# A change to a kernel

A Trainium2 kernel in raw Bass. Each change is traced through the code before it is run; then its result is given, and at the end why.

## The inputs

From the reference program:

~~~python
kernel_name = 'mk_audio_tower_d1_tok_audfeat512_r4_8bbcc0'
~~~

The reference program's inputs, by name, type and shape:

~~~text
x: float32 [8, 750, 128]
L0_tok_WQ: float32 [3, 128, 128]
L0_tok_WK: float32 [3, 128, 128]
L0_tok_WV: float32 [3, 128, 128]
L0_tok_BQ: float32 [128]
L0_tok_BK: float32 [128]
L0_tok_BV: float32 [128]
L0_attn_expand: float32 [128, 544]
L0_attn_project: float32 [256, 128]
L0_attn_position_bias_mult: float32 []
L0_ffn_router_w: float32 [64, 128]
L0_ffn_w1: float32 [512, 128]
L0_ffn_b1: float32 [512]
L0_ffn_w2: float32 [128, 512]
L0_ffn_b2: float32 [128]
~~~

## The kernel

This version passes the check below. Parts that the changes do not touch are left out, as marked.

~~~python
from contextlib import ExitStack
import concourse.bass as bass
from concourse import mybir
F32 = mybir.dt.float32
BF16 = mybir.dt.bfloat16
U32 = mybir.dt.uint32
ALU = mybir.AluOpType
ACT = mybir.ActivationFunctionType
AX = mybir.AxisListType
P = 128
B, LX = 8, 750
TAPS = 3
L = LX - TAPS + 1
NT = -(-L // P)
LP = NT * P
REST = L - (NT - 1) * P
HALF = L // 2
NH, DH = 8, 16
GH = 4
NG = NH // GH
KS = 6 * DH
KM = KS + 2
STEPS = NG * 2 * NT
LAG = 9
# ... lines 25 to 30 left out
QT = NT // 2
QL = QT * P
# ... lines 33 to 38 left out
def rows(t):
    return P if t < NT - 1 else REST
# ... lines 41 to 47 stand in the diff
        return ctx.enter_context(nc.psum_tensor(name, shape, dt))
    def sem(name):
        return ctx.enter_context(nc.semaphore(name))
# ... lines 51 to 60 left out
    parts = {n: sb("parts_" + n, [P, 3, LP], BF16) for n in "qk"}
# ... lines 62 to 72 left out
    ps_pv = psum("ps_pv", [P, 512], F32)
# ... lines 74 to 105 left out
    mx_turned = sem("b_mx_turned")
    mx_copied = sem("b_mx_copied")
# ... lines 108 to 115 stand in the diff
        return 4 * n - 2 + ("q", "k", "v0", "v1").index(which) + 1
    def bank_of(n, i):
        if n == 0:
            return ps_a[:, i, :] if i < 5 else ps_pv
# ... lines 120 to 124 left out
    def replicate_q(eng, n, u, t):
        eng.dma_start(q_rep[DH * t:DH * (t + 1), n % 2, u, :, :],
                      parts["q"][:, Q_PART[t], QL * u:QL * (u + 1)]).then_inc(q_rep_done[u], 16)
    def replicate_k(eng, n, g, t):
        eng.dma_start(k_rep[DH * t:DH * (t + 1), n % 2, GH * g:GH * (g + 1), :],
                      parts["k"][GH * DH * g:GH * DH * (g + 1), K_PART[t], :]).then_inc(k_rep_done[g], 16)
    def probs_step(it, s):
        cb, cs = (it, s - LAG) if s >= LAG else (it - 1, s + STEPS - LAG)
# ... lines 133 to 138 left out
    def _(sp):
# ... lines 140 to 176 left out
        for it in range(B):
# ... lines 178 to 209 left out
    def _(pool):
# ... lines 211 to 222 left out
        def first_third(i):
            w, cols, _ = first_piece(i)
            pool.wait_ge(p_mid, i + 1)
            pool.tensor_tensor(parts[w][:, 2, cols], qk_e[:, "qk".index(w), cols], parts[w][:, 1, cols], ALU.subtract).then_inc(p_split, 1)
# ... lines 227 to 244 left out
        for it in range(B):
# ... lines 246 to 285 left out
    def _(act):
# ... lines 287 to 295 left out
        def first_high(i):
            w, cols, _ = first_piece(i)
            act.wait_ge(z_copied, i + 1)
            act.copy(parts[w][:, 0, cols], qk_z[:, "qk".index(w), cols]).then_inc(p_hi, 1)
        def first_middle(i):
            w, cols, _ = first_piece(i)
# ... lines 302 to 385 left out
        for it in range(B + 1):
            if it in (1, B - 2):
                ahead["bias_exp"](act, it // (B - 2))
            for s in range(STEPS):
                c = probs_step(it, s)
                for j in range(GH):
                    if c and (it < B or j % 2 == 0):
                        cb, cs = c
# ... lines 394 to 405 left out
    def _(dve):
# ... lines 407 to 422 left out
        def first_residue(i):
            w, cols, _ = first_piece(i)
# ... lines 425 to 427 left out
        def copy_qk(n, i):
# ... lines 429 to 434 left out
            dve.tensor_scalar(qk_z[:, w, cols], bank_of(n, i)[:, 0:HALF], b_col["qk"[w]][:, 0:1], None, ALU.add).then_inc(z_copied, 1)
        def copy_v(n, r):
# ... lines 437 to 440 left out
            dve.tensor_tensor(v_z[:, t].rearrange("p (n d) -> p n d", d=P),
                              bank_of(n, 4 + r)[:, 0:nt * P].rearrange("p (n d) -> p n d", d=P),
                              bv_row[:, :].unsqueeze(1).broadcast_to([P, nt, P]), ALU.add).then_inc(z_copied, 1)
# ... lines 444 to 447 left out
        def elu_v(n, r):
            t, nt = slice(4 * r * P, (4, NT)[r] * P), (4, 2)[r]
            dve.wait_ge(z_negd, passed(n, f"v{r}"))
            if n > 1:
                dve.wait_ge(pv_done, (n - 1) * STEPS)
# ... lines 453 to 466 stand in the diff
            if m > 0:
# ... lines 468 to 473 left out
        def row_max(it, s, c):
# ... lines 475 to 477 left out
            if c < 2:
                col += c * QT
                dve.tensor_reduce(neg_max[0:rows(t), 0, col:col + 1], ps_a[0:rows(t), c, :], AX.X, ALU.max, negate=True).then_inc(sc_max, 1)
# ... lines 481 to 484 left out
        def between(it, s, c):
            n, at = it + 1, (s, c)
            if n < B:
                if at == (0, 0):
                    copy_qk(n, 1)
                if it > 0 and at in ((3, 1), (6, 0)):
                    copy_qk(n, 2 + (s - 3) // 3)
                if at in ((11, 0), (12, 0)):
                    copy_v(n, ((11, 0), (12, 0)).index(at))
                if it > 0 and at == (2, 2):
                    elu_qk(n, "q")
                if it > 0 and at == (10, 0):
                    elu_qk(n, "k")
                if at in ((15, 2), (18, 0)):
                    elu_v(n, ((15, 2), (18, 0)).index(at))
            if at == (21, 1) and n + 1 < B:
                copy_qk(n + 1, 0)
            if at == (1, 0) and it > 0:
                maxima(it - 1, 3)
            if at in ((6, 0), (12, 1), (18, 0)):
                maxima(it, s // 6 - 1)
# ... lines 506 to 512 stand in the diff
                elu_qk(n, "qk"[(s - 9) // 2])
            if it > 1 and at in ((19, 0), (20, 0), (20, 1), (22, 0)):
                part = ((19, 0), (20, 0), (20, 1), (22, 0)).index(at)
                if part == 0:
                    for done in spread_done:
                        dve.wait_ge(done, SPREAD * (it - 1))
                ahead["statistics"](dve, it - 2, plain_wait, part)
            if it == 1 and at == (13, 0):
                ahead["bias_sigmoid"](dve, 0)
            if it == B - 2 and at in ((13, 0), (14, 0), (15, 0)):
                ahead["normalise"](dve, 0, 2 * (s - 13), 2 * (s - 13) + 2)
            if it == B - 1 and at == (3, 1):
                ahead["repeat_weights"](dve)
            if 2 <= it <= 5 and at in ((13, 0), (15, 0)):
                ahead["bias_sigmoid"](dve, 2 * it - 3 + s // 15)
        def last(s):
            if s == 0:
                maxima(B - 1, 3)
            if s in (0, 1):
                ahead["row_max"](dve, first_bank(2 * s), 0, 2 * s)
                ahead["row_max"](dve, first_bank(2 * s + 1), 0, 2 * s + 1)
            if s in (2, 3):
                ahead["row_max"](dve, first_bank(s + 2), 0, s + 2)
            if s == 3:
# ... lines 537 to 544 stand in the diff
                        dve.wait_ge(done, SPREAD * (B - 1))
                ahead["statistics"](dve, B - 2, plain_wait, s - 6)
# ... lines 547 to 554 left out
        for it in range(B):
# ... lines 556 to 562 left out
    def _(pe):
        held = []
        def take(reader, value):
            if held:
                pe.wait_ge(*held.pop())
            held.append((reader, value))
            return ps_misc
# ... lines 570 to 652 left out
        def turn_maxima(mb, k):
            m = mb * QUARTERS + k
            bank = take(mx_copied, m + 1)
# ... lines 656 to 672 left out
        for _ in range(9):
# ... lines 674 to 689 left out
        def apply_group(it, s):
            p = s - LAG - 3
            cb, cs = (it, p) if p >= 0 else (it - 1, p + STEPS)
# ... lines 693 to 741 left out
        def last_step(s, c):
# ... lines 743 to 760 left out
            if s == 5:
                ahead["turn_max"](pe, take(ahead["S"]["y_maxT"], 1), 0)
        for it in range(B):
            for s in range(0, STEPS, 3):
                three_steps(it, s)
        for s in range(11):
            last_step(s, probs_step(B, s))
QK = 16
E2 = 256
NE, CAP = 64, 128
FFN = 512
# ... lines 772 to 775 left out
def gated_ahead(nc, ctx, hall, expand, project, pos_mult, router_T, w1_T, b1, w2_T, b2):
    def sb(name, shape, dt):
        return ctx.enter_context(nc.sbuf_tensor(name, shape, dt))
    def sem(name):
        return ctx.enter_context(nc.semaphore(name))
    expand_sb = sb("expand_sb", [P, 2 * QK + 2 * E2], F32)
    qk_w = sb("qk_w", [P, 2, 6, QK], F32)
# ... lines 783 to 799 left out
    take_out = sb("take_out", [KS, 2, 2], F32)
# ... lines 801 to 808 left out
    nx2T = sb("nx2T", [P, LP], F32)
# ... lines 810 to 816 stand in the diff
    loaded = sem("g_loaded")
    made = sem("g_made")
    by_term = sem("g_by_term")
# ... lines 820 to 828 stand in the diff
    first_qk = sem("g_first_qk")
    first_z = sem("g_first_z")
    first_split = sem("g_first_split")
    def scale(n, which, t=None):
        return rs_all[:, bass.ds((n * 3 + which) * NT + (t or 0), NT if t is None else 1)]
    def load(sp):
        for dst, src in ((expand_sb[:, :], expand), (project_sb[:, :, :], project.rearrange("(a p) n -> p a n", a=2)),
                         (router_sb[:, :], router_T), (w1_sb[:, :], w1_T), (w2_sb[:, :, :], w2_T.rearrange("(f p) n -> p f n", f=NF)),
                         (b1_col[:, :], b1), (b2_row[:, :], bass.AP(tensor=b2.tensor, offset=0, ap=[[0, P], [1, P]]))):
            sp.dma_start(dst, src).then_inc(loaded, 16)
    def load_mult(sp):
        sp.dma_start(mult_col[:, :], bass.AP(tensor=pos_mult.tensor, offset=0, ap=[[0, P], [1, 1]])).then_inc(mult_loaded, 16)
    def distances(pool):
        count = [0]
        def step(ins):
            count[0] += 1
            ins.then_inc(dist_made, 1)
            pool.wait_ge(dist_made, count[0])
# ... lines 847 to 853 left out
    def constants(pool):
        count = [0]
        def step(ins):
            count[0] += 1
            ins.then_inc(made, 1)
            pool.wait_ge(made, count[0])
        def select(t, op, fill, base, per_partition, per_column):
            step(pool.affine_select(out=t, in_=t, compare_op=op, fill=fill, base=base,
                                    pattern=[[per_column, t.shape[-1]]], channel_multiplier=per_partition))
# ... lines 863 to 871 left out
        step(pool.memset(ones_bf[:, :], 1.0))
        step(pool.memset(take_out[:, :, :], 0.0))
        for n, which, edges in ((0, 0, ((3, -1.0),)), (0, 1, ((5, -1.0),)),
# ... lines 875 to 883 stand in the diff
    def bias_exp(act, k):
# ... lines 885 to 889 left out
    def bias_sigmoid(dve, k):
# ... lines 891 to 893 left out
        else:
            cols = slice(L * (k - 1) // PIECES, L * k // PIECES)
            dve.reciprocal(bias_fac[:, cols], bias_fac[:, cols]).then_inc(biased, 1)
    def repeat_weights(dve):
# ... lines 898 to 903 stand in the diff
                dve.bn_stats(st2[:, t, :], hall[:, bass.ds(n * LP + t * P, P)]).then_inc(S["x_stat"], 1)
        if part in (None, 3):
            wait_apart(dve, S["x_pool"], n * 8 + 8)
            wait_apart(dve, S["x_stat"], n * NT + NT)
            for t in range(NT):
                dve.bn_aggr(mv2[:, t, :], st2[:, t, :]).then_inc(S["x_agg"], 1)
    def start_scales(pool):
        pool.memset(half_neg[:, :], -0.5).then_inc(S["x_pool"], 8)
    def scales(pool, n, wait_apart):
        def step(k, ins):
            ins.then_inc(S["x_pool"], 1)
            wait_apart(pool, S["x_pool"], n * 8 + k + 9)
        r, nmr, r2 = (scale(n, i) for i in range(3))
        wait_apart(pool, S["x_agg"], n * NT + NT)
# ... lines 918 to 925 left out
    def second_norm(pool, n, wait_apart):
        wait_apart(pool, S["x_nx1"], n + 1)
        if not isinstance(n, int) or n > 0:
            wait_apart(pool, S["x_turned"], n)
        pool.tensor_tensor(nx2[:, :, :], nx1[:, :, :], scale(n, 2).unsqueeze(2).broadcast_to([P, NT, P]),
                           ALU.mult).then_inc(S["x_nx2"], 1)
    def normalise(dve, n, lo=0, hi=NT):
        dve.wait_ge(S["x_pool"], n * 8 + 12)
        if not isinstance(n, int) or n > 0:
            dve.wait_ge(S["x_hn"], n)
# ... lines 936 to 938 left out
        if hi == NT:
            last.then_inc(S["x_nx1"], 1)
    def turn_first(pe, take, half):
        if half == 0:
            pe.wait_ge(made, N_MADE)
            pe.wait_ge(S["x_nx2"], 1)
        bank = take(first_copied, 1) if half == 0 else take(S["x_nx2T"], 1)
        for t in range(4 * half, (4, NT)[half]):
            last = pe.transpose(bank[:, (t - 4 * half) * P:(t - 4 * half + 1) * P], nx2[:, t, :], ident[:, :])
        last.then_inc(S["x_turned"] if half else first_turned, 1)
    def turned_first(act, bank, half):
        act.wait_ge(S["x_turned"] if half else first_turned, 1)
        lo, hi = 4 * half * P, (4, NT)[half] * P
        act.copy(nx2T[:, lo:hi], bank[:, 0:hi - lo]).then_inc(S["x_nx2T"] if half else first_copied, 1)
    def qk_first(pe, take, i):
# ... lines 954 to 960 stand in the diff
    def z_first(act, bank, i):
        act.wait_ge(first_qk, i + 1)
        act.copy(left_a[:, i // 2, HALF * (i % 2):HALF * (i % 2) + HALF], bank[0:KS, 0:HALF]).then_inc(first_z, 1)
    def split_first(pool, j):
# ... lines 965 to 971 stand in the diff
        step(2, pool.tensor_tensor(left_a[:, j, :], left_a[:, j, :], parts, ALU.add))
        step(3, pool.tensor_copy(part_b[:, j, :], left_a[:, j, :]))
# ... lines 974 to 985 stand in the diff
                                 start=False, stop=True)
        last.then_inc(S["y_sc"], 1)
    def row_max(dve, o, n, t):
        if n == 0 and t == 0:
            dve.wait_ge(made, N_MADE)
# ... lines 991 to 998 left out
    def turn_max(pe, o, n):
        pe.wait_ge(S["y_split"], n + 1)
        pe.transpose(o[:, 0:P // 2].bitcast(BF16), nmax_parts[:, :], ident_bf[:, :]).then_inc(S["y_turned_max"], 1)
    def turned_max(act, o, n):
        act.wait_ge(S["y_turned_max"], n + 1)
        if n > 0:
            act.wait_ge(S["y_rows"], n * 16)
# ... lines 1006 to 1012 stand in the diff
    return dict(
        expand_sb=expand_sb, by_term=by_term, biased=biased, bias_exp=bias_exp,
        bias_sigmoid=bias_sigmoid, repeat_weights=repeat_weights, qk_w=qk_w, project_sb=project_sb,
# ... lines 1016 to 1018 left out
        bias_fac=bias_fac, take_out=take_out, half_neg=half_neg, mv2=mv2, st2=st2, rs=rs, nx1=nx1,
        nx2=nx2, hn=hn, loaded=loaded, made=made, S=S, N_MADE=N_MADE, load=load, load_mult=load_mult, distances=distances,
        constants=constants, statistics=statistics, scales=scales, start_scales=start_scales,
# ... lines 1022 to 1028 stand in the diff
    items = []
    def add(yes, unit, *named):
        items.extend((name, unit, i, banks) for name, i, banks in named if yes)
    scores = [("scores", t, 1 if P * (t + 1) <= 512 else 2) for t in range(NT)]
    scores_T = [("scores_T", k, 1 if L - P * k <= 512 else 2) for k in range(NT)]
    if it == 0:
# ... lines 1035 to 1041 stand in the diff
    add(w, it - 2, ("ffn2", 2, 1))
    add(z, it - 1, ("turn3", 0, 2))
    add(x, it + 1, ("turn2", 0, 2))
    add(it > 0 and y, it, *scores[3:NT])
# ... lines 1046 to 1059 stand in the diff
    return items
def places():
    at, bank = {}, 0
    for it in range(-1, B + 2):
        for name, unit, i, banks in order_of(it):
            if bank + banks > 8:
                bank = 0
            at[name, unit, i] = (bank, banks)
            bank = (bank + banks) % 8
# ... lines 1069 to 1075 stand in the diff
        return ctx.enter_context(nc.semaphore(name))
    by_term, expand_sb, qk_w, project_sb, router_sb = (G[n] for n in "by_term expand_sb qk_w project_sb router_sb".split())
    w1_sb, w2_sb, b1_col, b2_row = (G[n] for n in "w1_sb w2_sb b1_col b2_row".split())
    ident, ident_bf, mask_q, mask_k = (G[n] for n in "ident ident_bf mask_q mask_k".split())
    before_bf, ones_bf, expert, take_out = (G[n] for n in "before_bf ones_bf expert take_out".split())
# ... lines 1081 to 1086 stand in the diff
    localT = sb("localT", [P, LP], F32)
    p_off = [sum(LP - P * j for j in range(k)) for k in range(NT + 1)]
# ... lines 1089 to 1119 left out
    table = sb("table", [P, 2], F32)
    banks = ctx.enter_context(nc.psum_tensor("banks", [P, 8, 512], F32))
# ... lines 1122 to 1128 stand in the diff
        "z_topf", "z_is", "z_d", "z_e", "z_sum", "z_p1", "z_p2", "z_w", "z_chosen", "z_weights", "z_ranked", "z_rank",
        "z_kept", "z_place", "z_gate", "z_f1", "z_hid", "z_f2", "z_yb", "z_yg", "z_out", "z_stored")} | G["S"]
    block = ctx.enter_context(nc.Block())
# ... lines 1132 to 1136 left out
    def halves(name, n, i=0):
        return pair(name, n, i)[:, :, 0:HALF]
    def in_two(ap):
        return ap.rearrange("p (a l) -> p a l", a=2)
    @block.sync
    def _(sp):
        def store(n):
            sp.wait_ge(S["z_out"], n + 1)
            sp.dma_start(out[n, 0:(NT - 1) * P, :].rearrange("(t p) c -> p t c", p=P), y_out[:, 0:NT - 1, :]).then_inc(S["z_stored"], 16)
            sp.dma_start(out[n, (NT - 1) * P:L, :], y_out[0:REST, NT - 1, :]).then_inc(S["z_stored"], 16)
        def store_last(n):
            sp.wait_ge(S["z_out"], n + 4)
            sp.dma_start(out[n, 0:4 * P, :].rearrange("(t p) c -> p t c", p=P), y_out[:, 0:4, :]).then_inc(S["z_stored"], 16)
            sp.wait_ge(S["z_out"], n + 5)
# ... lines 1151 to 1164 stand in the diff
    def _(pool):
        def inverse_root(n):
# ... lines 1167 to 1178 left out
        def weights(n):
            pool.wait_ge(S["z_p1"], n + 1)
            pool.tensor_tensor(prob_2[:, :], lg_e[:, :, NE], prob_1[:, :], ALU.mult).then_inc(S["z_p2"], 1)
            pool.tensor_tensor(is_1[:, :, :], is_1[:, :, :], prob_1[:, :].unsqueeze(2).broadcast_to([P, NT, NE]),
                               ALU.mult).then_inc(S["z_w"], 1)
            pool.wait_ge(S["z_p2"], n + 1)
            pool.tensor_tensor(is_2[:, :, :], is_2[:, :, :], prob_2[:, :].unsqueeze(2).broadcast_to([P, NT, NE]),
                               ALU.mult).then_inc(S["z_w"], 1)
# ... lines 1187 to 1198 left out
        for it in range(B + 2):
# ... lines 1200 to 1215 left out
    def _(act):
# ... lines 1217 to 1234 left out
        def turned_3(n):
            act.wait_ge(S["z_turned"], n + 1)
            act.copy(nx3T[:, :], flat("turn3", n)[:, 0:LP]).then_inc(S["z_nx3T"], 1)
        def hidden(n, f):
# ... lines 1239 to 1245 left out
            else:
                act.activation(in_two(hid[:, f, 0:L]), halves("ffn1", n, f), ACT.Gelu, bias=b1_col[:, f:f + 1]).then_inc(S["z_hid"], 1)
        def turned_2(n):
            act.wait_ge(S["x_turned"], n + 1)
            act.copy(nx2T[:, :], flat("turn2", n)[:, 0:LP]).then_inc(S["x_nx2T"], 1)
        def exponential(n, k):
            w = L - P * k
            act.wait_ge(S["y_st"], n * NT + k + 1)
            act.activation(p_raw[0:rows(k), p_off[k]:p_off[k] + w], flat("scores_T", n, k)[0:rows(k), 0:w], ACT.Exp,
                           scale=QK ** -0.5).then_inc(S["y_raw"], 1)
        def router_exp(n):
            act.wait_ge(S["z_d"], n * 2 + 2)
# ... lines 1258 to 1269 stand in the diff
        for k in range(NT):
# ... lines 1271 to 1275 left out
            values(0, j)
# ... lines 1277 to 1287 stand in the diff
                local(it, 0)
# ... lines 1289 to 1306 left out
                act.activation(table[:, 1:2], table[:, 0:1], ACT.Exp)
# ... lines 1308 to 1327 stand in the diff
        dve.memset(vals[:, :, P:P + 1], 1.0).then_inc(setup, 1)
        dve.memset(carry[:, :, :], 0.0).then_inc(setup, 1)
        dve.memset(localT[:, L:LP], 0.0).then_inc(setup, 1)
        dve.memset(hid[:, 0:2, L:LP], 0.0).then_inc(setup, 1)
        dve.memset(hid[:, 2:NF, L:LP], 0.0).then_inc(setup, 1)
        dve.wait_ge(setup, N_SETUP)
        dve.wait_ge(made, G["N_MADE"])
# ... lines 1335 to 1343 left out
        def scale_3(n):
            dve.wait_ge(S["z_r"], n + 1)
            dve.scalar_tensor_tensor(rs["znmr"][:, :], mv3[:, :, 0], -1.0, rs["zr"][:, :], ALU.mult, ALU.mult).then_inc(S["z_nmr"], 1)
# ... lines 1347 to 1415 left out
        def ranks(n):
            dve.wait_ge(S["z_ranked"], n + 1)
            r = flat("ranks", n)
            dve.tensor_tensor(rank[:, :, :], r[:, 0:NT * NE].rearrange("p (t e) -> p t e", e=NE),
                              carry[:, 0, :].unsqueeze(1).broadcast_to([P, NT, NE]), ALU.add).then_inc(S["z_rank"], 1)
# ... lines 1421 to 1425 left out
        def probabilities(n):
# ... lines 1427 to 1431 left out
            dve.reciprocal(prob_1[:, :], sum_e[:, :]).then_inc(S["z_p1"], 1)
        def gates(n):
            dve.wait_ge(S["z_weights"], n + 1)
            dve.wait_ge(S["z_rank"], n * 3 + 3)
            dve.scalar_tensor_tensor(kept[:, :, :], rank[:, :, :], float(CAP), is_1[:, :, :], ALU.is_lt, ALU.mult).then_inc(S["z_kept"], 1)
# ... lines 1437 to 1440 left out
        def weigh(n, k):
            w = L - P * k
# ... lines 1443 to 1456 stand in the diff
            dve.reciprocal(inv[:, :].rearrange("p (a t) -> p a t", a=2), o[:, :, :, P]).then_inc(S["y_inv"], 1)
            dve.wait_ge(S["y_inv"], n + 1)
            for a in range(2):
                last = dve.tensor_tensor(att[:, 3 * a:3 * a + 3, :], o[:, a, :, 0:P],
                                         inv[:, 3 * a:3 * a + 3].unsqueeze(2).broadcast_to([P, 3, P]), ALU.mult)
            last.then_inc(S["y_norm"], 1)
        def sum_2(n):
            dve.wait_ge(S["y_proj"], n + 1)
            dve.wait_ge(S["x_hn"], n + 1)
# ... lines 1466 to 1469 left out
        for it in range(-1, B + 2):
# ... lines 1471 to 1474 left out
            if it == 0:
                for k in range(NT):
                    weigh(it, k)
                for j in range(2):
# ... lines 1479 to 1490 stand in the diff
                local(it, 0)
# ... lines 1492 to 1510 left out
                places_kept(B - 1)
# ... lines 1512 to 1517 stand in the diff
                for done in spread_done:
                    dve.wait_ge(done, SPREAD * B)
                G["statistics"](dve, B - 1, plain_wait)
            if 0 <= it < B - 2:
# ... lines 1522 to 1537 stand in the diff
                sum_2(it)
        gates_last(B - 1)
        for j in range(len(PARTS)):
            result_last(B - 1, j)
# ... lines 1542 to 1548 stand in the diff
            first, k = AT[name, n, i]
            for b in range(first, first + k):
                if b in tenants:
                    pe.wait_ge(*tenants[b])
                tenants[b] = (S[reader], value)
            return flat(name, n, i)
        def pieces(lo, hi):
            return [(a, min(b, hi)) for a, b in ((lo, 512), (512, 1024)) if a < min(b, hi)] if lo < 512 else [(lo, hi)]
        def turn(o, src):
            for t in range(NT):
                last = pe.transpose(o[:, t * P:(t + 1) * P], src[:, t, :], ident[:, :])
            return last
        def turn_2(n):
# ... lines 1562 to 1573 stand in the diff
            o = take("local", n, j, "x_localT", n * 2 + j + 1)
            for a in range(2):
                c = 2 * QK + a * E2
                last = pe.matmul(o[:, 512 * a:512 * a + HALF], expand_sb[:, c:c + P], nx2T[:, j * HALF:(j + 1) * HALF],
                                 start=True, stop=True)
            last.then_inc(S["x_loc"], 1)
        def values(n, j):
# ... lines 1581 to 1587 left out
            last.then_inc(S["x_val"], 1)
        def scores(n, t):
            G["scores"](pe, take("scores", n, t, "y_max", n * NT + t + 1), n, t)
        def turn_max(n):
            G["turn_max"](pe, take("turn_max", n, 0, "y_maxT", n + 1), n)
        def scores_T(n, k):
            o = take("scores_T", n, k, "y_raw", n * NT + k + 1)
            if k == 0:
                pe.wait_ge(S["y_rows"], n * 16 + 16)
            if n == 0 and k == 4:
                pe.wait_ge(o_inv, 4 * B)
# ... lines 1599 to 1614 stand in the diff
                    q = p_off[k] + P * (t - k)
                    last = pe.matmul(o[:, c:c + P + 1], p_T[0:rows(k), q:q + P], vals[0:rows(k), k, :],
                                     start=(k == 0), stop=(k == t))
            last.then_inc(S["y_att"], 1)
# ... lines 1619 to 1622 left out
        def project(n):
            o = take("project", n, 0, "y_h2", n + 1)
            pe.wait_ge(S["x_localT"], n * 2 + 2)
# ... lines 1626 to 1678 left out
            values(0, j)
# ... lines 1680 to 1688 stand in the diff
            x, y, z, w = 0 < it + 1 < B, 0 <= it < B, 0 <= it - 1 < B, 0 <= it - 2 < B
# ... lines 1690 to 1709 left out
            if y:
                turn_max(it)
# ... lines 1712 to 1717 stand in the diff
                ranks(it - 1)
# ... lines 1719 to 1722 left out
                ffn2(it - 1, 0)
# ... lines 1724 to 1736 stand in the diff
            if y:
                turn_att(it)
                project(it)
def build(nc, x, wq, wk, wv, bq, bk, bv, expand, project, pos_mult, router_T, w1_T, b1, w2_T, b2, out):
    with ExitStack() as whole:
        hall = whole.enter_context(nc.sbuf_tensor("hall", [P, B * LP], F32))
        out_n = whole.enter_context(nc.sbuf_tensor("out_n", [P, NG, BLOCKS, DH], F32))
# ... lines 1744 to 1749 stand in the diff
            sp.wait_ge(o_done, cb * 4 + 2 * g + 2)
            for j in range(GH):
                for c in range(P // 32):
# ... lines 1753 to 1758 stand in the diff
            if u == 0 and cb > 0:
                pool.wait_ge(spread_done[i // 2], SPREAD * cb)
# ... lines 1761 to 1767 stand in the diff
        with ExitStack() as ctx:
            gated_units(nc, ctx, ahead, outputs_of, out)
def kernel(**inputs):
    import numpy as np
    import concourse.bacc as bacc
    from concourse.bass_utils import run_bass_kernel_spmd
# ... lines 1774 to 1797 left out
~~~

## The check

Each version is built for the chip and then run in the instruction-level simulator with its race detector on. The run must end, and the outputs must be finite and agree with the reference within bounds. A version can fail by a data race, a semaphore race, a deadlock, NaN or inf, wrong values, a read of memory that it has not written, or a refusal by the build. The simulator fills memory that was never written with NaN and refuses most reads of bytes that still belong to an earlier tile. The race detector takes semaphore waits and drains, with what follows from them, as order. Queue order serves between TensorE's matmuls and transposes, except in the row-tile case below; on another engine it does not order a compute instruction's write after an earlier compute instruction's read, whatever the distance. It also counts as data races, when nothing orders them, two engines on one PSUM bank and 32-partition quadrant, reads included; two matmuls from different row tiles of one tiling mode into one bank and quadrant; and two Pool instructions in which different Q7 cores both read or both write the same 16 partitions, the cores being counted from each operand's start partition. A wait on an engine's compute instruction covers its earlier compute instructions. Most reads of SBUF or PSUM bytes last written under another tensor's name are refused, padding included.

## Change 1, to the kernel above

~~~diff
--- before.py
+++ after.py
@@ -41,7 +41,7 @@
 def plain_wait(eng, sem, value):
     eng.wait_ge(sem, value)
 def token_attention(nc, ctx, outputs_of, ahead, x, wq, wk, wv, bq, bk, bv):
-    hall, out_r, inv_sum, o_inv, o_done, spread_done, weigh_outputs, spread = outputs_of
+    hall, out_r, inv_sum, o_inv, o_done, pv_done, pv_copied, turn_outputs, spread_done, weigh_outputs, spread = outputs_of
     def sb(name, shape, dt):
         return ctx.enter_context(nc.sbuf_tensor(name, shape, dt))
     def psum(name, shape, dt):
@@ -108,8 +108,6 @@
     mx_rows = sem("b_mx_rows")
     st_full = sem("c_st_full")
     p_ready = sem("c_p_ready")
-    pv_done = sem("c_pv_done")
-    pv_copied = sem("c_pv_copied")
     block = ctx.enter_context(nc.Block())
     PADDED = 5
     def passed(n, which):
@@ -453,14 +451,6 @@
             dve.tensor_tensor(v_hat[:, n % 2, 4 * r * NH:(4 * r + nt) * NH, 0:DH],
                               v_z[:, t].rearrange("p (n d) -> p n d", d=DH),
                               v_e[:, t].rearrange("p (n d) -> p n d", d=DH), ALU.max).then_inc(v_ready, 1)
-        def outputs(cb, i):
-            k = cb * 4 + i
-            dve.wait_ge(pv_done, cb * STEPS + NT * i + NT)
-            if k > 1:
-                dve.wait_ge(o_done, k - 1)
-            dve.transpose(out_r[:, k % 2, :], ps_pv[:, 0:QL]).then_inc(pv_copied, 1)
-            dve.wait_ge(pv_copied, k + 1)
-            dve.reciprocal(inv_sum[:, k % 2, :], out_r[:, k % 2, :].rearrange("p (b d) -> p b d", d=32)[:, :, DH]).then_inc(o_inv, 1)
         def maxima(mb, k):
             m, w = mb * QUARTERS + k, GH * QT
             dve.wait_ge(sc_max, mb * 72 + 18 * k + 18)
@@ -506,7 +496,7 @@
             if at in ((16, 0), (23, 1), (5, 1), (11, 0)):
                 i = ((16, 0), (23, 1), (5, 1), (11, 0)).index(at)
                 if i < 2 or it > 0:
-                    outputs(it - i // 2, i)
+                    turn_outputs(dve, ps_pv, it - i // 2, i)
             if it == 0 and at in ((9, 0), (10, 0)):
                 elu_v(0, s - 9)
             if it == 0 and at in ((9, 2), (11, 1)):
@@ -537,8 +527,8 @@
                 ahead["maxima"](dve, 0)
             if s == 4:
                 ahead["normalise"](dve, 1)
-            if s in (5, 11):
-                outputs(B - 1, 2 + (5, 11).index(s))
+            if s == 5:
+                turn_outputs(dve, ps_pv, B - 1, 2)
             if s in (6, 7, 8, 9):
                 if s == 6:
                     for done in spread_done:
@@ -810,7 +800,9 @@
     part_a = sb("part_a", [KS, 2, L], BF16)
     left_a = sb("left_a", [KS, 2, L], F32)
     part_b = sb("part_b", [KS, 2, L], BF16)
-    qk_rep = sb("qk_rep", [KM, 2, LP], BF16)
+    qk_rep = sb("qk_rep", [KM, 2, 2, LP], BF16)
+    qk_w3 = sb("qk_w3", [P, 2, 3, QK], F32)
+    take_3 = sb("take_3", [KS, 2], F32)
     nmax = sb("nmax", [P, NT], F32)
     nmax_parts = sb("nmax_parts", [P, P], BF16)
     nmax_T = sb("nmax_T", [2 * NT, P], BF16)
@@ -820,9 +812,9 @@
     biased = sem("g_biased")
     mult_loaded = sem("g_mult_loaded")
     dist_made = sem("g_dist_made")
-    N_MADE = 24
+    N_MADE = 32
     N_DIST = 5
-    S = {n: sem("g_" + n) for n in ("x_stat", "x_agg", "x_pool", "x_nx1", "x_nx2", "x_hn", "x_turned", "x_nx2T", "x_rep",
+    S = {n: sem("g_" + n) for n in ("x_stat", "x_agg", "x_pool", "x_nx1", "x_nx2", "x_hn", "x_turned", "x_nx2T", "x_rep", "x_spread",
                                      "y_sc", "y_max", "y_hi", "y_split", "y_turned_max", "y_maxT", "y_rows")}
     first_turned = sem("g_first_turned")
     first_copied = sem("g_first_copied")
@@ -875,9 +867,14 @@
                                 (1, 0, ((1, -1.0), (3, 0.0), (4, -1.0), (5, 0.0))), (1, 1, ((2, -1.0), (3, 0.0)))):
             for term, fill in edges:
                 select(take_out[:, n, which:which + 1], ALU.is_ge, fill, term * QK - 1, -1, 0)
+        step(pool.memset(take_3[:, :], 0.0))
+        for which, edges in ((0, ((0, -1.0), (3, 0.0), (4, -1.0))), (1, ((2, -1.0), (3, 0.0), (5, -1.0)))):
+            for term, fill in edges:
+                select(take_3[:, which:which + 1], ALU.is_ge, fill, term * QK - 1, -1, 0)
         step(pool.iota(expert_i[:, :], pattern=[[1, NE]], base=0, channel_multiplier=0))
         step(pool.tensor_copy(expert[:, :], expert_i[:, :]))
-        step(pool.memset(qk_rep[KS:KM, 1, :], 1.0))
+        for i in range(2):
+            step(pool.memset(qk_rep[KS:KM, i, 1, :], 1.0))
         step(pool.memset(nmax[:, :], 0.0))
         step(pool.memset(nmax_parts[:, :], 0.0))
         assert count[0] == N_MADE
@@ -898,6 +895,7 @@
         dve.wait_ge(loaded, 16 * 7)
         for j in range(2):
             dve.tensor_copy(qk_w[:, j, :, :], expand_sb[:, QK * j:QK * j + QK].unsqueeze(1).broadcast_to([P, 6, QK])).then_inc(by_term, 1)
+            dve.tensor_copy(qk_w3[:, j, :, :], expand_sb[:, QK * j:QK * j + QK].unsqueeze(1).broadcast_to([P, 3, QK])).then_inc(by_term, 1)
     def statistics(dve, n, wait_apart, part=None):
         for t in range(NT):
             if part in (None, t // 2):
@@ -954,7 +952,7 @@
         j, h = i // 2, i % 2
         bank = take(first_z, i + 1)
         if i == 0:
-            pe.wait_ge(by_term, 2)
+            pe.wait_ge(by_term, 4)
             pe.wait_ge(S["x_nx2T"], 1)
         pe.matmul(bank[0:KS, 0:HALF], qk_w[:, j, :, :].rearrange("p a c -> p (a c)"), nx2T[:, h * HALF:(h + 1) * HALF],
                   start=True, stop=True).then_inc(first_qk, 1)
@@ -965,7 +963,7 @@
         def step(k, ins):
             ins.then_inc(first_split, 1)
             pool.wait_ge(first_split, 5 * j + k + 1)
-        parts = qk_rep[0:KS, j, 0:L]
+        parts = qk_rep[0:KS, 0, j, 0:L]
         pool.wait_ge(first_z, 2 * j + 2)
         step(0, pool.tensor_copy(part_a[:, j, :], left_a[:, j, :]))
         step(1, pool.tensor_scalar(parts, part_a[:, j, :], take_out[:, j, 0:1], None, ALU.mult))
@@ -974,12 +972,14 @@
         step(4, pool.tensor_scalar(parts, part_b[:, j, :], take_out[:, j, 1:2], None, ALU.mult))
         pool.tensor_tensor(parts, left_a[:, j, :], parts, ALU.add).then_inc(S["x_rep"], 1)
     def scores(pe, o, n, t):
-        if t == 0:
-            pe.wait_ge(S["x_rep"], n * 2 + 2)
+        if t == 0 and n == 0:
+            pe.wait_ge(S["x_rep"], 2)
+        elif t == 0:
+            pe.wait_ge(S["x_spread"], 80 * n)
         w = min(P * (t + 1), L)
         for a, b in [(0, w)] if w <= 512 else [(0, 512), (512, w)]:
             diag = b == w
-            last = pe.matmul(o[0:rows(t), a:b], qk_rep[0:KS, 0, t * P:t * P + rows(t)], qk_rep[0:KS, 1, a:b],
+            last = pe.matmul(o[0:rows(t), a:b], qk_rep[0:KS, n % 2, 0, t * P:t * P + rows(t)], qk_rep[0:KS, n % 2, 1, a:b],
                              start=True, stop=not diag)
             if diag:
                 last = pe.matmul(o[0:rows(t), t * P:w], ident_bf[0:rows(t), 0:rows(t)], mask_q[0:rows(t), 0:rows(t)],
@@ -1006,7 +1006,7 @@
         act.copy(nmax_T[:, :], o[0:2 * NT, 0:P // 2].bitcast(BF16)).then_inc(S["y_maxT"], 1)
     def rows_of_max(sp, n):
         sp.wait_ge(S["y_maxT"], n + 1)
-        sp.dma_start(qk_rep[KS:KM, 0, :], nmax_T[:, :]).then_inc(S["y_rows"], 16)
+        sp.dma_start(qk_rep[KS:KM, n % 2, 0, :], nmax_T[:, :]).then_inc(S["y_rows"], 16)
     def residual(pool, n):
         pool.tensor_tensor(hn[:, n % 2, :, :], nx1[:, :, :], hall[:, bass.ds(n * LP, LP)].rearrange("p (t c) -> p t c", c=P),
                            ALU.add).then_inc(S["x_hn"], 1)
@@ -1022,7 +1022,7 @@
         second_norm=second_norm, normalise=normalise, residual=residual, nx2T=nx2T, part_a=part_a, left_a=left_a,
         part_b=part_b, qk_rep=qk_rep, turn_first=turn_first, turned_first=turned_first, qk_first=qk_first,
         z_first=z_first, split_first=split_first, scores=scores, row_max=row_max, maxima=maxima,
-        turn_max=turn_max, turned_max=turned_max, rows_of_max=rows_of_max)
+        turn_max=turn_max, turned_max=turned_max, rows_of_max=rows_of_max, qk_w3=qk_w3, take_3=take_3)
 PARTS = ((0, 2), (2, 4), (4, 6))
 def order_of(it):
     x, y, z, w = 0 < it + 1 < B, 0 <= it < B, 0 <= it - 1 < B, 0 <= it - 2 < B
@@ -1035,7 +1035,7 @@
         add(y, it, *scores_T, ("values", 0, 2), ("values", 1, 1), ("local", 0, 2), ("local", 1, 2))
         add(x, it + 1, ("turn2", 0, 2))
         add(y, it, ("attend", 0, 2))
-        add(x, it + 1, ("qk", 0, 2), ("qk", 1, 2))
+        add(x, it + 1, ("qk", 0, 2))
         add(y, it, ("turn_att", 0, 2), ("project", 0, 2))
         return items
     add(it > 0 and y, it, ("local", 0, 2), ("values", 0, 2), ("values", 1, 1), *scores[0:3], ("local", 1, 2))
@@ -1046,14 +1046,13 @@
     add(z, it - 1, ("logits", 0, 1), ("ffn1", 0, 2), ("ffn1", 1, 2))
     add(it > 0 and y, it, ("turn_max", 0, 1))
     add(z, it - 1, ("ffn1", 2, 2), ("ffn1", 3, 2))
+    add(x, it + 1, ("qk", 0, 2))
     add(y, it, scores_T[0])
     add(z, it - 1, ("ranks", 0, 1))
     add(y, it, *scores_T[1:3])
     add(z, it - 1, ("ffn2", 0, 1))
     add(y, it, *scores_T[3:5])
-    add(x, it + 1, ("qk", 0, 2))
     add(y, it, scores_T[5])
-    add(x, it + 1, ("qk", 1, 2))
     add(y, it, ("attend", 0, 2))
     add(z, it - 1, ("ffn2", 1, 1))
     add(y, it, ("turn_att", 0, 2), ("project", 0, 2))
@@ -1069,7 +1068,7 @@
     return at
 AT = places()
 def gated_units(nc, ctx, G, outputs_of, out):
-    hall, _, _, o_inv, _, spread_done, weigh_outputs, spread = outputs_of
+    hall, _, _, o_inv, _, _, _, turn_outputs, spread_done, weigh_outputs, spread = outputs_of
     def sb(name, shape, dt):
         return ctx.enter_context(nc.sbuf_tensor(name, shape, dt))
     def sem(name):
@@ -1081,6 +1080,7 @@
     bias_fac, biased, rs, half_neg = (G[n] for n in "bias_fac biased rs half_neg".split())
     nx2, hn, loaded, made = (G[n] for n in "nx2 hn loaded made".split())
     nx2T, part_a, left_a, part_b, qk_rep = (G[n] for n in "nx2T part_a left_a part_b qk_rep".split())
+    qk_w3, take_3 = (G[n] for n in "qk_w3 take_3".split())
     gel = sb("gel", [P, NT, P], F32)
     vals = sb("vals", [P, NT, P + 1], F32)
     gel_l = sb("gel_l", [P, 2, HALF], F32)
@@ -1122,7 +1122,7 @@
     setup = sem("g_setup")
     N_SETUP = 12
     S = {n: sem("g_" + n) for n in (
-        "x_qk", "x_part_a", "x_left", "x_part_b", "x_val", "x_gel", "x_vals", "x_loc", "x_gel_l", "x_localT",
+        "x_qk", "x_part_a", "x_left", "x_part_b", "x_last", "x_val", "x_gel", "x_vals", "x_loc", "x_gel_l", "x_localT",
         "y_st", "y_raw", "y_p", "y_att",
         "y_inv", "y_norm", "y_turned", "y_attT", "y_proj", "y_h2",
         "z_stat", "z_agg", "z_var", "z_r", "z_nmr", "z_nx3_act", "z_nx3_dve", "z_turned", "z_nx3T", "z_logit", "z_lg", "z_top", "z_topi",
@@ -1151,14 +1151,29 @@
             sp.dma_start(out[n, 4 * P:5 * P, :], y_out[:, 4, :]).then_inc(S["z_stored"], 16)
             sp.wait_ge(S["z_out"], n + 6)
             sp.dma_start(out[n, 5 * P:L, :], y_out[0:REST, 5, :]).then_inc(S["z_stored"], 16)
+        def spread_qk(n):
+            def move(j, at, src):
+                sp.dma_start(qk_rep[at:at + src.shape[0], n % 2, j, 0:L], src).then_inc(S["x_spread"], 16)
+            if n > 1:
+                sp.wait_ge(S["y_st"], (n - 1) * NT)
+            sp.wait_ge(S["x_part_a"], n)
+            move(0, 0, part_a[0:3 * QK, 0, :])
+            move(1, 5 * QK, part_a[5 * QK:6 * QK, 0, :])
+            sp.wait_ge(S["x_last"], n)
+            move(0, 3 * QK, part_a[0:3 * QK, 1, :])
+            move(1, 0, part_a[3 * QK:6 * QK, 1, :])
+            move(1, 3 * QK, part_a[3 * QK:5 * QK, 1, :])
         for it in range(B + 1):
             if it >= 2:
                 store(it - 2)
+            if 0 < it < B:
+                G["rows_of_max"](sp, it)
             if it == 0:
                 spread(sp, B - 1, 0)
+            if it + 1 < B:
+                spread_qk(it + 1)
+            if it == 0:
                 spread(sp, B - 1, 1)
-            elif it < B:
-                G["rows_of_max"](sp, it)
         store_last(B - 1)
         sp.wait_ge(S["z_stored"], 32 * (B - 1) + 48)
     @block.gpsimd
@@ -1258,12 +1273,14 @@
             if n > 0:
                 act.wait_ge(S["z_p2"], n)
             act.activation(lg_e[:, :, :], lg_d[:, :, :], ACT.Exp).then_inc(S["z_e"], 1)
-        def high(n, j):
-            act.wait_ge(S["x_qk"], n * 2 + j - 1)
-            act.copy(in_two(part_a[:, j, :]), halves("qk", n, j)[0:KS]).then_inc(S["x_part_a"], 1)
-        def middle(n, j):
-            act.wait_ge(S["x_left"], n * 2 + j - 1)
-            act.copy(part_b[:, j, :], left_a[:, j, :]).then_inc(S["x_part_b"], 1)
+        def high(n):
+            act.wait_ge(S["x_qk"], n)
+            if n > 1:
+                act.wait_ge(S["x_spread"], 80 * (n - 1))
+            act.copy(in_two(part_a[:, 0, :]), halves("qk", n)[0:KS]).then_inc(S["x_part_a"], 1)
+        def middle(n):
+            act.wait_ge(S["x_left"], n)
+            act.copy(part_b[:, 0, :], left_a[:, 0, :]).then_inc(S["x_part_b"], 1)
         def turned_att(n):
             act.wait_ge(S["y_turned"], n + 1)
             act.copy(attT[:, :], flat("turn_att", n)[:, 0:LP]).then_inc(S["y_attT"], 1)
@@ -1277,11 +1294,9 @@
         for j in range(2):
             local(0, j)
         turned_2(1)
-        for j in range(2):
-            high(1, j)
+        high(1)
+        middle(1)
         turned_att(0)
-        for j in range(2):
-            middle(1, j)
         for it in range(1, B + 1):
             x, y, z = 0 < it + 1 < B, 0 <= it < B, 0 <= it - 1 < B
             if y:
@@ -1308,20 +1323,19 @@
             if y:
                 for k in range(NT):
                     exponential(it, k)
-            if x:
-                high(it + 1, 0)
-                high(it + 1, 1)
+                    if x and k == 0:
+                        high(it + 1)
+                    if x and k == 3:
+                        middle(it + 1)
             if z:
                 router_exp(it - 1)
             if y:
                 act.activation(table[:, 1:2], table[:, 0:1], ACT.Gelu)
-            if x:
-                middle(it + 1, 0)
-                middle(it + 1, 1)
             if y:
                 turned_att(it)
     @block.vector
     def _(dve):
+        turn_outputs(dve, banks[:, 6, :], B - 1, 3)
         dve.memset(table[:, :], 0.0).then_inc(setup, 1)
         for k in range(NT):
             dve.memset(p_T[:, p_off[k + 1] - (LP - L):p_off[k + 1]], 1.0).then_inc(setup, 1)
@@ -1443,14 +1457,14 @@
             dve.wait_ge(S["y_raw"], n * NT + k + 1)
             dve.tensor_tensor(p_T[0:rows(k), p_off[k]:p_off[k] + w], p_raw[0:rows(k), p_off[k]:p_off[k] + w],
                               bias_fac[0:rows(k), 0:w], ALU.mult).then_inc(S["y_p"], 1)
-        def left(n, j):
-            dve.wait_ge(S["x_part_a"], n * 2 + j - 1)
-            dve.scalar_tensor_tensor(in_two(left_a[:, j, :]), in_two(part_a[:, j, :]), take_out[:, j, 0:1], halves("qk", n, j)[0:KS],
+        def left(n):
+            dve.wait_ge(S["x_part_a"], n)
+            dve.scalar_tensor_tensor(in_two(left_a[:, 0, :]), in_two(part_a[:, 0, :]), take_3[:, 0:1], halves("qk", n)[0:KS],
                                      ALU.mult, ALU.add).then_inc(S["x_left"], 1)
-        def rest(n, j):
-            dve.wait_ge(S["x_part_b"], n * 2 + j - 1)
-            dve.scalar_tensor_tensor(qk_rep[0:KS, j, 0:L], part_b[:, j, :], take_out[:, j, 1:2], left_a[:, j, :],
-                                     ALU.mult, ALU.add).then_inc(S["x_rep"], 1)
+        def rest(n):
+            dve.wait_ge(S["x_part_b"], n)
+            dve.scalar_tensor_tensor(part_a[:, 1, :], part_b[:, 0, :], take_3[:, 1:2], left_a[:, 0, :],
+                                     ALU.mult, ALU.add).then_inc(S["x_last"], 1)
         def attended(n):
             dve.wait_ge(S["y_att"], n + 1)
             o = pair("attend", n)[:, :, 0:3 * (P + 1)].rearrange("p a (t c) -> p a t c", c=P + 1)
@@ -1479,12 +1493,10 @@
                     values(it, j)
                 for j in range(2):
                     local(it, j)
+                left(it + 1)
+                rest(it + 1)
+                attended(it)
                 G["normalise"](dve, it + 2)
-                attended(it)
-                for j in range(2):
-                    left(it + 1, j)
-                for j in range(2):
-                    rest(it + 1, j)
                 sum_2(it)
                 continue
             if y:
@@ -1512,6 +1524,10 @@
             if y:
                 for k in range(NT):
                     weigh(it, k)
+                    if x and k == 0:
+                        left(it + 1)
+                    if x and k == 4:
+                        rest(it + 1)
             if z and it < B:
                 transform(it - 1, 0)
             if it == 2:
@@ -1522,16 +1538,10 @@
                 G["normalise"](dve, it + 2)
             if z:
                 probabilities(it - 1)
-            if x:
-                left(it + 1, 0)
-                left(it + 1, 1)
             if y:
                 attended(it)
             if z and it < B:
                 transform(it - 1, 1)
-            if x:
-                rest(it + 1, 0)
-                rest(it + 1, 1)
             if z and it < B:
                 gates(it - 1)
             if y:
@@ -1542,7 +1552,7 @@
     @block.tensor
     def _(pe):
         pe.wait_ge(loaded, 16 * 7)
-        pe.wait_ge(by_term, 2)
+        pe.wait_ge(by_term, 4)
         pe.wait_ge(made, G["N_MADE"])
         tenants = {}
         def take(name, n, i, reader, value):
@@ -1562,12 +1572,11 @@
             o = take("turn2", n, 0, "x_nx2T", n + 1)
             pe.wait_ge(S["x_nx2"], n + 1)
             turn(o, nx2).then_inc(S["x_turned"], 1)
-        def qk(n, j):
-            o = take("qk", n, j, "x_left", n * 2 + j - 1)
-            if j == 0:
-                pe.wait_ge(S["x_nx2T"], n + 1)
+        def qk(n):
+            o = take("qk", n, 0, "x_left", n)
+            pe.wait_ge(S["x_nx2T"], n + 1)
             for h in range(2):
-                last = pe.matmul(o[0:KS, 512 * h:512 * h + HALF], qk_w[:, j, :, :].rearrange("p a c -> p (a c)"),
+                last = pe.matmul(o[0:KS, 512 * h:512 * h + HALF], qk_w3[:, :, :, :].rearrange("p j a c -> p (j a c)"),
                                  nx2T[:, h * HALF:(h + 1) * HALF], start=True, stop=True)
             last.then_inc(S["x_qk"], 1)
         def local(n, j):
@@ -1599,16 +1608,18 @@
             w = L - P * k
             for a, b in pieces(0, w):
                 diag = a == 0
-                last = pe.matmul(o[0:rows(k), a:b], qk_rep[0:KM, 1, k * P:k * P + rows(k)], qk_rep[0:KM, 0, k * P + a:k * P + b],
+                last = pe.matmul(o[0:rows(k), a:b], qk_rep[0:KM, n % 2, 1, k * P:k * P + rows(k)], qk_rep[0:KM, n % 2, 0, k * P + a:k * P + b],
                                  start=True, stop=not diag)
                 if diag:
                     last = pe.matmul(o[0:rows(k), 0:rows(k)], ident_bf[0:rows(k), 0:rows(k)], mask_k[0:rows(k), 0:rows(k)],
                                      start=False, stop=True)
             last.then_inc(S["y_st"], 1)
-        def attend(n):
+        def attend(n, between=None):
             o = take("attend", n, 0, "y_norm", n + 1)
             pe.wait_ge(S["x_vals"], n * 2 + 2)
             for t in range(NT):
+                if between and t == 3:
+                    between()
                 pe.wait_ge(S["y_p"], n * NT + t + 1)
                 c = 512 * (t // 3) + (P + 1) * (t % 3)
                 for k in range(t + 1):
@@ -1680,9 +1691,7 @@
         for j in range(2):
             local(0, j)
         turn_2(1)
-        attend(0)
-        for j in range(2):
-            qk(1, j)
+        attend(0, lambda: qk(1))
         turn_att(0)
         project(0)
         for it in range(1, B + 2):
@@ -1712,6 +1721,8 @@
             if z:
                 ffn1(it - 1, 2)
                 ffn1(it - 1, 3)
+            if x:
+                qk(it + 1)
             if y:
                 scores_T(it, 0)
             if z:
@@ -1724,13 +1735,8 @@
             if y:
                 scores_T(it, 3)
                 scores_T(it, 4)
-            if x:
-                qk(it + 1, 0)
             if y:
                 scores_T(it, 5)
-            if x:
-                qk(it + 1, 1)
-            if y:
                 attend(it)
             if z:
                 ffn2(it - 1, 1)
@@ -1744,6 +1750,8 @@
         out_r = whole.enter_context(nc.sbuf_tensor("out_r", [P, 2, QL], F32))
         inv_sum = whole.enter_context(nc.sbuf_tensor("inv_sum", [P, 2, QL // 32], F32))
         o_inv = whole.enter_context(nc.semaphore("c_o_inv"))
+        pv_done = whole.enter_context(nc.semaphore("c_pv_done"))
+        pv_copied = whole.enter_context(nc.semaphore("c_pv_copied"))
         o_done = whole.enter_context(nc.semaphore("c_o_done"))
         spread_done = [whole.enter_context(nc.semaphore(f"h_spread_done{g}")) for g in range(NG)]
         def spread(sp, cb, g):
@@ -1753,6 +1761,14 @@
                     dst = hall[32 * c:32 * c + 32, cb * LP:(cb + 1) * LP].rearrange("p (t c) -> p t c", c=P)
                     sp.dma_start(dst[:, :, GH * DH * g + DH * j:GH * DH * g + DH * j + DH],
                                  out_n[32 * j:32 * j + 32, g, c:BLOCKS:P // 32, :]).then_inc(spread_done[g], 16)
+        def turn_outputs(dve, bank, cb, i):
+            k = cb * 4 + i
+            dve.wait_ge(pv_done, cb * STEPS + NT * i + NT)
+            if k > 1:
+                dve.wait_ge(o_done, k - 1)
+            dve.transpose(out_r[:, k % 2, :], bank[:, 0:QL]).then_inc(pv_copied, 1)
+            dve.wait_ge(pv_copied, k + 1)
+            dve.reciprocal(inv_sum[:, k % 2, :], out_r[:, k % 2, :].rearrange("p (b d) -> p b d", d=32)[:, :, DH]).then_inc(o_inv, 1)
         def weigh_outputs(pool, cb, i):
             k, u = cb * 4 + i, i % 2
             pool.wait_ge(o_inv, k + 1)
@@ -1761,7 +1777,7 @@
             nb = QL // 32
             pool.tensor_tensor(out_n[:, i // 2, nb * u:nb * u + nb, :], out_r[:, k % 2, :].rearrange("p (b d) -> p b d", d=32)[:, :, 0:DH],
                                inv_sum[:, k % 2, :].unsqueeze(2).broadcast_to([P, nb, DH]), ALU.mult).then_inc(o_done, 1)
-        outputs_of = (hall, out_r, inv_sum, o_inv, o_done, spread_done, weigh_outputs, spread)
+        outputs_of = (hall, out_r, inv_sum, o_inv, o_done, pv_done, pv_copied, turn_outputs, spread_done, weigh_outputs, spread)
         ahead = gated_ahead(nc, whole, hall, expand, project, pos_mult, router_T, w1_T, b1, w2_T, b2)
         with ExitStack() as ctx:
             token_attention(nc, ctx, outputs_of, ahead, x, wq, wk, wv, bq, bk, bv)
~~~

### Trace

1. Hunks in order.
- Tuple unpack: `pv_done, pv_copied, turn_outputs` come from `outputs_of`; the two local semaphores go.
- `outputs` leaves the first unit's vector code; `turn_outputs(dve, ps_pv, ...)` replaces it. In `last`, only `s == 5` (index 2) remains.
- `qk_rep` becomes [KM, 2, 2, LP]; `qk_w3`, `take_3` are new; `N_MADE` 24 to 32; semaphores `x_spread`, `x_last`.
- `constants`: 1 memset and 6 selects for `take_3`, two memsets of the ones rows. `by_term` grows to 4.
- `split_first`, `scores`, `rows_of_max`: slot index on `qk_rep`, waits on `x_spread`.
- `order_of`: one two-bank `qk` unit, moved.
- `spread_qk` on sync: five DMAs from `part_a` to `qk_rep`.
- Scalar and vector: `high`, `middle`, `left`, `rest` run once per unit.
- Second unit's vector queue opens with `turn_outputs(dve, banks[:, 6, :], B - 1, 3)`.
- Tensor: one `qk(n)` with `qk_w3`; `attend(0, lambda: qk(1))`.
- `build`: `pv_done`, `pv_copied`, `turn_outputs` at the outer level.

2. Does the `constants` assertion hold? One memset, then 3 + 3 selects for `take_3`, is 7; the ones memset goes from 1 to 2, adding 1. 24 + 8 = 32, equal to `N_MADE`. `by_term` gets two increments for each of two j, so 4, matching both waits. Closed.

3. Are the split values right? The select keeps partitions up to `term * QK - 1` and fills the rest. `take_3[:, 0]` ends as -1 on terms 0 to 2, 0 on term 3, -1 on terms 4 and 5. `take_3[:, 1]` ends as 0 on terms 0 and 1, -1 on term 2, 0 on terms 3 and 4, -1 on term 5. With q in terms 0 to 2 and k in 3 to 5, `part_a[:, 0]` holds high parts everywhere; `part_a[:, 1]` holds q: middle, middle, low and k: high, middle, low.
The moves build q rows as high ×3, middle, middle, low, and k rows as high, middle, low (0 to 47), high, middle (48 to 79), high (80 to 95, from `part_a[5*QK:6*QK, 0, :]`). The six products are hh, hm, hl, mh, mm, lh. Closed by the five `move` lines.

4. Are the moves ordered? Each unit adds 5 × 16 = 80 to `x_spread`. For n = 1: `x_part_a` ≥ 1, two moves, `x_last` ≥ 1, three moves; `scores(1)` waits 80. For n = 2, slot 0: sync waits `y_st` ≥ 6, all of `scores_T(0)`, so the old slot is read out. `high(2)` waits `x_spread` ≥ 80 before overwriting `part_a`; `rest(2)` follows it through `x_left` and `x_part_b`. For n = 7, the wait is `y_st` ≥ 36, the six steps of units 0 to 5, and slot 1 was last used by unit 5. The full sum is required at each wait, and unit n+1's moves cannot start before `high(n+1)` passed 80n, so no other increments fill it. DMA ordering by the full completion count is what the Trainium skill asks for under "DMA: Bandwidth & Descriptors". Closed.

5. Can `rows_of_max(n)` collide with the moves? It writes partitions 96 and 97 of slot n % 2; the moves write 0 to 95. For n = 2 it comes after sync's wait on `y_st` ≥ 6. The ones rows 96 and 97 of slot 1, k side, are written by the new memsets, and tensor waits `made`. Closed.

6. Can sync block the rest? At it = 0 `spread_qk(1)` precedes `spread(sp, B - 1, 1)` and waits for `x_last` ≥ 1. `rest(1)` needs `high(1)`, `left(1)`, `middle(1)`, which need `qk(1)`, issued inside `attend(0)` after t = 2. That needs `y_p` 3 and `nx2T` of unit 1, whose visible chain asks nothing of the last spread. At it ≥ 1 `rows_of_max(it)` now precedes `spread_qk(it+1)`, and `qk(it+1)` follows `turn_max(it)` on tensor. Scalar runs `high` after exponential 0 and vector runs `left` after `weigh` 0, matching the tensor order. No cycle appears.

7. Is the shared matmul legal? `qk_w3` flattened is 96 stationary columns, fp32, against 374 moving columns per bank, within 512. Vector `left` has one PSUM tensor input (`halves("qk", n)[0:KS]`) and one SBUF input, both from partition 0. The Trainium skill's page on PSUM allows one PSUM input. Scalar's read of those banks ends before vector's, by `x_part_a`. Closed.

8. Space: `qk_rep` grows by 3072 bytes per partition, `qk_w3` by 384, `take_3` by 8. The total cannot be formed, since most allocations are left out.

9. Now the moved read. In the first unit `ps_pv = psum("ps_pv", [P, 512], F32)` is allocated through the inner `ctx`, and the value products go into it, counted by `pv_done`. Output index 3 of unit B - 1 = 7 was formerly transposed in that unit's `last`, from `ps_pv`. Now it is the opening vector line of `gated_units`, from `banks[:, 6, :]`.
Numbers: k = 31; wait `pv_done` ≥ 7 × 24 + 6 × 3 + 6 = 192 = B × STEPS; wait `o_done` ≥ 30; then `dve.transpose(out_r[:, 1, :], bank[:, 0:QL])` reads columns 0 to 383 of bank 6. The waits can be met: 192 is all steps of the first unit, and `weigh_outputs` carries `o_done`.

10. Is bank 6 overwritten before that read? The kept line `pe.wait_ge(o_inv, 4 * B)` at `n == 0 and k == 4` holds tensor until the 32nd reciprocal, which follows this transpose. The units listed before `scores_T` at it = 0 are partly left out, so its bank number is not computed; the hold nevertheless shows the intent that bank 6 still contains the first unit's data. On ordering alone, nothing printed breaks.

11. Who wrote those bytes, and under which name? `banks = ctx.enter_context(nc.psum_tensor("banks", [P, 8, 512], F32))` is a fresh tensor in the second `ExitStack`, after `token_attention` has released `ps_pv`. The transpose is the first vector line of that block, and no write to `banks[:, 6, :]` under the name `banks` can provide the data: the wanted values are the last six steps of the value products, written as `ps_pv`. If bank 6 is where `ps_pv` lay, its bytes were last written under another tensor's name, which the check refuses. If `ps_pv` lay elsewhere, bank 6 was still last written by a first-unit tensor, or never, and the read fails in the same class. A tensor write to bank 6 as `banks` before the transpose would only replace the needed data.

12. Do the outer-level tensors share the problem? `out_r`, `inv_sum`, `hall`, `qk_rep`, `part_a`, `left_a` come from `whole` and keep their names across both units. Only the PSUM operand changes its name. This finding does not close.

13. Weighing. The split, moves, slots, counts and queue orders hold on the printed lines. The read of `banks[:, 6, :]` is met on every schedule, as soon as `pv_done` reaches 192 and `o_done` reaches 30, before the second unit's vector work begins. The forecast is a refused read of memory that still belongs to the first unit's `ps_pv`.

Verdict before the run: it reads memory that it has not written, or goes out of bounds (chance of passing: 7 in 100).

### Result

The version read memory that it had not written, or went out of bounds.

~~~text
RuntimeError: Attempt to read data for psum tensor banks (id: 4) accessed memory that's potentially conflicting with
  - ps_pv (line 48, 
~~~

## Why change 1 failed

Another version passed the same check. Against the failing version:

~~~diff
--- before.py
+++ after.py
@@ -755,6 +755,7 @@
                 three_steps(it, s)
         for s in range(11):
             last_step(s, probs_step(B, s))
+    return ps_pv
 QK = 16
 E2 = 256
 NE, CAP = 64, 128
@@ -1067,7 +1068,7 @@
             bank = (bank + banks) % 8
     return at
 AT = places()
-def gated_units(nc, ctx, G, outputs_of, out):
+def gated_units(nc, ctx, G, outputs_of, ps_pv, out):
     hall, _, _, o_inv, _, _, _, turn_outputs, spread_done, weigh_outputs, spread = outputs_of
     def sb(name, shape, dt):
         return ctx.enter_context(nc.sbuf_tensor(name, shape, dt))
@@ -1335,7 +1336,7 @@
                 turned_att(it)
     @block.vector
     def _(dve):
-        turn_outputs(dve, banks[:, 6, :], B - 1, 3)
+        turn_outputs(dve, ps_pv, B - 1, 3)
         dve.memset(table[:, :], 0.0).then_inc(setup, 1)
         for k in range(NT):
             dve.memset(p_T[:, p_off[k + 1] - (LP - L):p_off[k + 1]], 1.0).then_inc(setup, 1)
@@ -1780,9 +1781,9 @@
         outputs_of = (hall, out_r, inv_sum, o_inv, o_done, pv_done, pv_copied, turn_outputs, spread_done, weigh_outputs, spread)
         ahead = gated_ahead(nc, whole, hall, expand, project, pos_mult, router_T, w1_T, b1, w2_T, b2)
         with ExitStack() as ctx:
-            token_attention(nc, ctx, outputs_of, ahead, x, wq, wk, wv, bq, bk, bv)
+            ps_pv = token_attention(nc, ctx, outputs_of, ahead, x, wq, wk, wv, bq, bk, bv)
         with ExitStack() as ctx:
-            gated_units(nc, ctx, ahead, outputs_of, out)
+            gated_units(nc, ctx, ahead, outputs_of, ps_pv, out)
 def kernel(**inputs):
     import numpy as np
     import concourse.bacc as bacc
~~~

The second unit's vector queue opens with `turn_outputs(dve, banks[:, 6, :], B - 1, 3)`. Its wait is `pv_done` at 7 × 24 + 6 × 3 + 6 = 192, so the first unit's value products are finished, and they were written through `ps_pv`. `dve.transpose(out_r[:, k % 2, :], bank[:, 0:QL])` then reads columns 0 to 383 of a plane of `banks`, a different tensor allocated after the first `ExitStack` closed. The simulator finds the bytes still belonging to `ps_pv`, and its message names both tensors. The deciding rule is the check's: most reads of bytes last written under another tensor's name are refused, and this vector read is one of them.

The repair returns `ps_pv` from `token_attention`, passes it to `gated_units` and uses it in the call. Waits, increments and writers are unchanged, so what is repaired is the name of the operand. If plane 6 is exactly the old `ps_pv` bank, which is likely since each is one 2 KiB bank and the message reports overlap, the repair satisfies the checker and changes no byte read.

A chip has no tensor names, and the PSUM page of the Trainium skill says nothing resets PSUM data within a process. Likely only the checker objects; not run on a chip. `pe.wait_ge(o_inv, 4 * B)` holds tensor's later work until the 32nd reciprocal.

The trace in hindsight. The forecast was right, and by the real cause. Step 11 decided it: the wanted values were "written as `ps_pv`" while the read goes through `banks`. Two remarks in it are false, though neither bears on the verdict. Step 6 says `high` after exponential 0 and `left` after `weigh` 0 are "matching the tensor order", but tensor issues `qk(it + 1)` before `scores_T(it, 0)`; the passing version keeps this order, so it makes no cycle. Step 10 says the units before `scores_T` at it = 0 are "partly left out", but `order_of` and `places` are printed in full. Recounted: `N_MADE` 24 + 8 = 32, 80 `x_spread` increments per unit, k = 31, `pv_done` 192, growth 3072, 384 and 8 bytes, all as stated. Step 11 left open where `ps_pv` lay; the message settles that its memory overlaps the read. Step 8's space total rested on left-out lines. Step 10's bank number could be computed: `order_of(-1)` adds nothing and `scores_T` comes first at it = 0, with 2, 2, 1, 1, 1 and 1 banks from bank 0, so `scores_T` 4 takes bank 6, which is where the wait on `o_inv` at `k == 4` stands. The other version passes with the split, moves and slots of steps 2 to 7 untouched, so the doubts closed there stay closed in the simulator.

To carry over. When a read is moved past the end of its PSUM tensor's allocation scope, check that it still uses the tensor name under which the bytes were written, even if the semaphores order it and the bank is the same.
